# A change to a kernel

A Trainium2 kernel in Tile for eight cores. Each change is traced through the code before it is run; then its result is given, and at the end why.

## The inputs

From the reference program:

~~~python
kernel_name = 'mk_decoder_postln_d1_seqx_r8_27a9ef'
~~~

The reference program's inputs, by name, type and shape, before any split over the cores:

~~~text
x: bfloat16 [32, 128, 128]
ctx_1024: bfloat16 [32, 128, 128]
L0_attn_W_in: bfloat16 [512, 128]
L0_attn_conv_w: bfloat16 [256, 1, 4]
L0_attn_conv_b: bfloat16 [256]
L0_attn_W_x: bfloat16 [96, 256]
L0_attn_W_dt: bfloat16 [256, 64]
L0_attn_b_dt: bfloat16 [256]
L0_attn_A_log: bfloat16 [256, 16]
L0_attn_D_skip: bfloat16 [256]
L0_attn_W_out: bfloat16 [128, 256]
L0_xattn_W_Q: bfloat16 [128, 128]
L0_xattn_W_K: bfloat16 [128, 128]
L0_xattn_W_V: bfloat16 [128, 128]
L0_xattn_W_O: bfloat16 [128, 128]
L0_ffn_w_red: bfloat16 [128, 16]
L0_ffn_wg: bfloat16 [8, 16]
L0_ffn_w1: bfloat16 [8, 128, 512]
L0_ffn_b1: bfloat16 [8, 512]
L0_ffn_w2: bfloat16 [8, 512, 128]
L0_ffn_b2: bfloat16 [8, 128]
~~~

## The kernel

This version passes the check below. Lines that stand in the diff are not repeated here, as marked.

~~~python
from concourse import bass, mybir
# ... lines 2 to 7 stand in the diff
OP = mybir.AluOpType
# ... lines 9 to 14 stand in the diff
        "ctx_1024": (ALL, None, None),
        "L0_attn_W_dt": (ALL, None),
        "L0_attn_b_dt": (ALL,),
        "L0_attn_A_log": (ALL, None),
        "L0_attn_D_skip": (ALL,),
    }
def kernel(tc, ins, outs):
# ... lines 22 to 46 stand in the diff
        SY.dma_start(out=wz[:], in_=ins["L0_attn_W_in"][256:512, :].rearrange("(c e) d -> e c d", c=2))
        wo_m = tl("wo_m", [128, 256], BF)
        SY.dma_start(out=wo_m[:], in_=ins["L0_attn_W_out"][:, :])
# ... lines 50 to 89 stand in the diff
        mask = tl("mask", [128, 4, 32])
        G.memset(mask[:], 1.0)
        G.affine_select(out=mask[:], in_=mask[:], compare_op=OP.is_ge, fill=0.0, base=0,
# ... lines 93 to 232 stand in the diff
                for j in range(4):
# ... lines 234 to 244 stand in the diff
                for h in range(8):
                    T.matmul(ps[:, 0, 2, :], id16[:], ee[:, h // 2, h % 2, :], start=(h == 0), stop=(h == 7),
                             skip_group_check=True)
                ls = sa.tile([128, 128], F32, name="ls")
                S.activation(ls[:], ps[:, 0, 2, :], AF.Ln)
                ri = sa.tile([128, 1, 128], F16, name="ri")
                S.activation(ri[:, 0, :], ls[:], AF.Exp, scale=-1.0)
                at = sa.tile([128, 8, 128], F16, name="at")
                V.tensor_tensor(out=at[:], in0=ee[:].rearrange("p j g q -> p (j g) q"),
                                in1=ri[:].to_broadcast([128, 8, 128]), op=OP.mult)
                for hh in range(8):
                    j, g = hh // 2, hh % 2
# ... lines 257 to 320 stand in the diff
            V.tensor_reduce(out=su[:], in_=le[:], axis=AX.X, op=OP.add)
            sc = tl("sc", [128, 4])
            V.reciprocal(out=sc[:], in_=su[:])
# ... lines 324 to 343 stand in the diff
        mv = tl("mv", [128, 4, 2])
        for i in range(4):
            V.bn_stats(out=st[:, i, :], in_=acc[:, i, :])
            V.bn_aggr(out=mv[:, i, :], in_=st[:, i, :])
        ve = tl("ve", [128, 4])
        V.tensor_scalar(out=ve[:], in0=mv[:, :, 1], scalar1=1e-5, scalar2=None, op0=OP.add)
        hf = tl("hf", [128, 4])
        V.memset(hf[:], -0.5)
        r3 = tl("r3", [128, 4])
        G.tensor_tensor(out=r3[:], in0=ve[:], in1=hf[:], op=OP.pow)
        mine = tl("mine", [128, 4, 128], BF)
        for i in range(4):
            V.tensor_scalar(out=mine[:, i, :], in0=acc[:, i, :], scalar1=mv[:, i, 0:1], scalar2=r3[:, i:i + 1],
                            op0=OP.subtract, op1=OP.mult)
# ... lines 358 to 362 stand in the diff
~~~

## The check

Each version is built for the chip and then run in the instruction-level simulator with its race detector on. The run must end, and the outputs must be finite and agree with the reference within bounds. A version can fail by a data race, a semaphore race, a deadlock, NaN or inf, wrong values, a read of memory that it has not written, or a refusal by the build. The simulator fills memory that was never written with NaN and refuses most reads of bytes that still belong to an earlier tile. Tile gives a tile its slot at its first write; tiles of one tag take their slots in the order in which the code first writes them, while other ready work may be reordered; a deadlock over slots is found when the kernel is built.

## Change 1, to the kernel above

~~~diff
--- before.py
+++ after.py
@@ -2,6 +2,7 @@
 from concourse.masks import make_identity
 from concourse.kernels.custom_comms.mesh import tile_mesh_allgather_device
 F32 = mybir.dt.float32
+F32R = mybir.dt.float32r
 BF = mybir.dt.bfloat16
 F16 = mybir.dt.float16
 AF = mybir.ActivationFunctionType
@@ -9,6 +10,7 @@
 AX = mybir.AxisListType
 GROUPS = [list(range(8))]
 ALL = ("core_a", "core_b", "hbm")
+LNEXP = "natural_log_exp_and_others"
 def input_shard_spec():
     return {
         "x": (ALL, None, None),
@@ -22,25 +24,22 @@
     nc = tc.nc
     out = outs[0]
     V, S, G, T, SY = nc.vector, nc.scalar, nc.gpsimd, nc.tensor, nc.sync
+    def after(a, b):
+        tc.add_manual_dep(a.ins, b.ins.name,
+                          mybir.DependencyInfo(mybir.DependencyClass.NoSync, mybir.DependencyReason.DATA),
+                          reason="order")
     with tc.sbuf_pool(name="sb", bufs=1) as sb:
         def tl(name, shape, dt=F32):
             return sb.tile(shape, dt, name=name)
-        S.preload_act_table_set("natural_log_exp_and_others")
+        pre = S.preload_act_table_set(LNEXP)
         wx = tl("wx", [64, 256], BF)
         SY.dma_start(out=wx[:], in_=ins["L0_attn_W_x"][0:64, :])
+        wd = tl("wd", [32, 65], BF)
+        SY.dma_start(out=wd[:, 0:64], in_=ins["L0_attn_W_dt"][:, :])
         wbc = tl("wbc", [128, 2, 256], BF)
-        for i in range(2):
-            for k in range(8):
-                (SY if i == 0 else S).dma_start(
-                    out=wbc[16 * k:16 * k + 16, i, :],
-                    in_=ins["L0_attn_W_x"][64 + 16 * i:80 + 16 * i, :])
-        wd = tl("wd", [32, 65], BF)
-        G.dma_start(out=wd[:, 0:64], in_=ins["L0_attn_W_dt"][:, :])
-        G.dma_start(out=wd[:, 64:65], in_=ins["L0_attn_b_dt"][:].unsqueeze(1))
-        al = tl("al", [4, 128], BF)
-        G.dma_start(out=al[:], in_=ins["L0_attn_A_log"][:, :].rearrange("(g a) n -> g (a n)", g=4))
-        dsk = tl("dsk", [32, 1], BF)
-        G.dma_start(out=dsk[:], in_=ins["L0_attn_D_skip"][:].unsqueeze(1))
+        src = ins["L0_attn_W_x"][64:96, :]
+        SY.dma_start(out=wbc[:], in_=bass.AP(tensor=src.tensor, offset=src.offset,
+                                             ap=[[0, 8], [256, 16], [4096, 2], [1, 256]]))
         xin = tl("xin", [128, 4, 128], BF)
         SY.dma_start(out=xin[:], in_=ins["x"][:, :, :].rearrange("b t d -> t b d"))
         wz = tl("wz", [128, 2, 128], BF)
@@ -50,40 +49,19 @@
         cin = tl("cin", [128, 4, 128], BF)
         SY.dma_start(out=cin[:], in_=ins["ctx_1024"][:, :, :].rearrange("b t d -> t b d"))
         wqkvo = tl("wqkvo", [128, 4, 128], BF)
-        for i, n in enumerate("QKVO"):
+        for i, n in enumerate("KVQO"):
             SY.dma_start(out=wqkvo[:, i, :], in_=ins["L0_xattn_W_" + n][:, :])
-        wred = tl("wred", [128, 16], BF)
-        SY.dma_start(out=wred[:], in_=ins["L0_ffn_w_red"][:, :])
-        wg = tl("wg", [8, 16], BF)
-        SY.dma_start(out=wg[:], in_=ins["L0_ffn_wg"][:, :])
-        b1 = tl("b1", [8, 512], BF)
-        SY.dma_start(out=b1[:], in_=ins["L0_ffn_b1"][:, :])
-        b2 = tl("b2", [1, 8, 128], BF)
-        SY.dma_start(out=b2[:], in_=ins["L0_ffn_b2"][:, :].unsqueeze(0))
         w1 = tl("w1", [128, 8, 512], BF)
         SY.dma_start(out=w1[:], in_=ins["L0_ffn_w1"][:, :, :].rearrange("e d f -> d e f"))
         w2 = tl("w2", [128, 8, 4, 128], BF)
         SY.dma_start(out=w2[:], in_=ins["L0_ffn_w2"][:, :, :].rearrange("e (p c) d -> p e c d", c=4))
-        idf = tl("idf", [128, 128])
-        make_identity(nc, idf[:])
         idb = tl("idb", [128, 128], BF)
-        V.tensor_copy(out=idb[:], in_=idf[:])
-        nid = tl("nid", [128, 128], BF)
-        V.tensor_scalar(out=nid[:], in0=idf[:], scalar1=-1.0, scalar2=None, op0=OP.mult)
-        cen = tl("cen", [128, 128], BF)
-        V.tensor_scalar(out=cen[:], in0=idf[:], scalar1=-1.0 / 128, scalar2=None, op0=OP.add)
-        one_f = tl("one_f", [32, 128])
-        V.memset(one_f[:], 1.0)
-        ones16 = tl("ones16", [128, 128], F16)
-        V.memset(ones16[:], 1.0)
-        id16 = tl("id16", [128, 128], F16)
-        V.tensor_copy(out=id16[:], in_=idf[:])
-        avg = tl("avg", [128, 128], BF)
-        V.memset(avg[:], 1.0 / 128)
-        onesb = tl("onesb", [1, 128], BF)
-        V.memset(onesb[:], 1.0)
-        eps = tl("eps", [128, 1])
-        V.memset(eps[:], 1e-5)
+        make_identity(nc, idb[:])
+        G.dma_start(out=wd[:, 64:65], in_=ins["L0_attn_b_dt"][:].unsqueeze(1))
+        al = tl("al", [4, 128], BF)
+        G.dma_start(out=al[:], in_=ins["L0_attn_A_log"][:, :].rearrange("(g a) n -> g (a n)", g=4))
+        dsk = tl("dsk", [1, 32], BF)
+        G.dma_start(out=dsk[:], in_=ins["L0_attn_D_skip"][:].unsqueeze(0))
         tio = tl("tio", [128, 128])
         G.iota(tio[:], pattern=[[1, 128]], base=0, channel_multiplier=0,
                allow_small_or_imprecise_dtypes=True)
@@ -93,140 +71,224 @@
                         pattern=[[128, 4], [-16, 32]], channel_multiplier=1)
         G.affine_select(out=mask[:], in_=mask[:], compare_op=OP.is_ge, fill=0.0, base=15,
                         pattern=[[-128, 4], [16, 32]], channel_multiplier=-1)
-        vpad = tl("vpad", [128, 4, 8, 128], F16)
-        G.memset(vpad[:], 0.0)
-        wqp = tl("wqp", [128, 2, 4, 32])
-        V.memset(wqp[:], 0.0)
+        tri = tl("tri", [128, 128])
+        G.memset(tri[:], 1.0)
+        G.affine_select(out=tri[:], in_=tri[:], compare_op=OP.is_ge, fill=0.0, base=0,
+                        pattern=[[1, 128]], channel_multiplier=-1)
+        wred = tl("wred", [128, 16], BF)
+        G.dma_start(out=wred[:], in_=ins["L0_ffn_w_red"][:, :])
+        wg = tl("wg", [8, 16], BF)
+        G.dma_start(out=wg[:], in_=ins["L0_ffn_wg"][:, :])
+        b1 = tl("b1", [8, 512], BF)
+        G.dma_start(out=b1[:], in_=ins["L0_ffn_b1"][:, :])
+        b2 = tl("b2", [1, 8, 128], BF)
+        G.dma_start(out=b2[:], in_=ins["L0_ffn_b2"][:, :].unsqueeze(0))
+        e0 = tl("e0", [1, 128], BF)
+        V.memset(e0[:], 0.0)
+        V.memset(e0[:, 0:1], 1.0)
+        eps = tl("eps", [128, 1])
+        V.memset(eps[:], 1e-5)
+        dl = tl("dl", [65, 2], BF)
+        V.memset(dl[64:65, 0:1], 1.0)
+        V.memset(dl[64:65, 1:2], 0.0)
+        avg = tl("avg", [128, 128], BF)
+        V.memset(avg[:], 1.0 / 128)
+        onesb = tl("onesb", [1, 128], BF)
+        V.memset(onesb[:], 1.0)
+        wqp = tl("wqp", [128, 2, 4, 32], F32R)
+        V.memset(wqp[:].bitcast(F32), 0.0)
         wkp = tl("wkp", [128, 2, 4, 32], BF)
         V.memset(wkp[:], 0.0)
-        with tc.psum_pool(name="pa", bufs=1) as pa:
-            dl = tl("dl", [65, 1])
-            V.memset(dl[64:65, :], 1.0)
-            V.tensor_reduce(out=dl[0:64, :], in_=wx[:], axis=AX.X, op=OP.add)
-            bc = tl("bc", [128, 2])
-            V.tensor_reduce(out=bc[:], in_=wbc[:], axis=AX.X, op=OP.add)
-            bcp = tl("bcp", [128, 1])
-            V.tensor_tensor(out=bcp[:], in0=bc[:, 0:1], in1=bc[:, 1:2], op=OP.mult)
-            pwd = pa.tile([65, 32], BF, name="pwd")
-            T.transpose(pwd[:], wd[:], idb[0:32, 0:32])
-            wdt = tl("wdt", [65, 32, 16])
-            V.tensor_copy(out=wdt[:], in_=pwd[:].unsqueeze(2).to_broadcast([65, 32, 16]))
-            pal = pa.tile([128, 4], BF, name="pal")
-            T.transpose(pal[:], al[:], idb[0:4, 0:4])
-            ea = tl("ea", [128, 4])
-            S.activation(ea[:], pal[:], AF.Exp)
-            pt = pa.tile([128, 4], F32, name="pt")
-            for g in range(4):
-                T.matmul(pt[:, g:g + 1], wdt[:, 8 * g:8 * g + 8, :], dl[:], start=True, stop=True)
-            nab = tl("nab", [128, 4])
-            S.activation(nab[:], pt[:], AF.Abs)
-            ex = tl("ex", [128, 4])
-            S.activation(ex[:], nab[:], AF.Exp, scale=-1.0)
-            l1 = tl("l1", [128, 4])
-            S.activation(l1[:], ex[:], AF.Ln, bias=1.0)
-            de = tl("de", [128, 4])
-            V.scalar_tensor_tensor(out=de[:], in0=pt[:], scalar=0.0, in1=l1[:], op0=OP.max, op1=OP.add)
-            nde = tl("nde", [128, 4])
-            V.tensor_scalar(out=nde[:], in0=de[:], scalar1=-1.0, scalar2=None, op0=OP.mult)
-            aa = tl("aa", [128, 4])
-            V.scalar_tensor_tensor(out=aa[:], in0=ea[:], scalar=1e30, in1=nde[:], op0=OP.min, op1=OP.mult)
-            wv_ = tl("wv_", [128, 4])
-            V.tensor_scalar(out=wv_[:], in0=de[:], scalar1=bcp[:], scalar2=None, op0=OP.mult)
-            lw = tl("lw", [128, 4, 32])
-            V.tensor_tensor(out=lw[:], in0=mask[:], in1=wv_[:].unsqueeze(2).to_broadcast([128, 4, 32]), op=OP.mult)
-            pw = tl("pw", [128, 4, 128])
-            pu = pa.tile([32, 128], F32, name="pu")
-            for g in range(4):
-                S.activation(pw[:, g, :], tio[:], AF.Exp, scale=aa[:, g:g + 1])
-                T.matmul(pu[:], lw[:, g, :], pw[:, g, :], start=(g == 0), stop=(g == 3))
-            dsf = tl("dsf", [32, 1])
-            V.tensor_copy(out=dsf[:], in_=dsk[:])
-            ymine = tl("ymine", [32, 128])
-            V.tensor_tensor_scan(out=ymine[:], data0=one_f[:], data1=pu[:], initial=dsf[:], op0=OP.mult, op1=OP.add)
-            yall = tl("yall", [32, 8, 128])
-            tile_mesh_allgather_device(tc, yall[:], ymine[:], "R p f -> S p R f", replica_groups=GROUPS)
+        pm_cm = tc.psum_pool(name="pm", bufs=1)
+        pm = pm_cm.__enter__()
+        def bank(name, shape, dt=F32):
+            return pm.tile(shape, dt, name=name, tag="s", bufs=6)
+        def bank2(name, shape, dt=F32):
+            return pm.tile(shape, dt, name=name, tag="d", bufs=1)
+        dlf = tl("dlf", [64, 1])
+        V.tensor_reduce(out=dlf[:], in_=wx[:], axis=AX.X, op=OP.add)
+        V.tensor_copy(out=dl[0:64, 0:1], in_=dlf[:])
+        V.tensor_tensor(out=dl[0:64, 1:2], in0=dlf[:], in1=dl[0:64, 0:1], op=OP.subtract)
+        pwd = bank("pwd", [65, 32], BF)
+        T.transpose(pwd[:], wd[:], idb[0:32, 0:32])
+        wdt = tl("wdt", [65, 32], BF)
+        V.tensor_copy(out=wdt[:], in_=pwd[:])
+        pal = bank("pal", [128, 4], BF)
+        T.transpose(pal[:], al[:], idb[0:4, 0:4])
+        ea = tl("ea", [128, 4])
+        a_ea = S.activation(ea[:], pal[:], AF.Exp)
+        nea = tl("nea", [128, 4])
+        V.tensor_scalar(out=nea[:], in0=ea[:], scalar1=1e30, scalar2=-1.0, op0=OP.min, op1=OP.mult)
+        pt = bank("pt", [128, 4])
+        for g in range(4):
+            for k in range(2):
+                T.matmul(pt[:, g:g + 1], wdt[:, 8 * g:8 * g + 8].unsqueeze(2).to_broadcast([65, 8, 16]),
+                         dl[:, k:k + 1], start=(k == 0), stop=(k == 1))
+        tm = tl("tm", [128, 4])
+        V.tensor_scalar(out=tm[:], in0=pt[:], scalar1=30.0, scalar2=None, op0=OP.min)
+        ex = tl("ex", [128, 4])
+        S.activation(ex[:], tm[:], AF.Exp)
+        l1 = tl("l1", [128, 4])
+        S.activation(l1[:], ex[:], AF.Ln, bias=1.0)
+        de = tl("de", [128, 4])
+        V.tensor_tensor(out=de[:], in0=pt[:], in1=l1[:], op=OP.max)
+        aa = tl("aa", [128, 4])
+        V.tensor_tensor(out=aa[:], in0=nea[:], in1=de[:], op=OP.mult)
+        bc = tl("bc", [128, 2])
+        V.tensor_reduce(out=bc[:], in_=wbc[:], axis=AX.X, op=OP.add)
+        bcp = tl("bcp", [128, 1])
+        V.tensor_tensor(out=bcp[:], in0=bc[:, 0:1], in1=bc[:, 1:2], op=OP.mult)
+        wv_ = tl("wv_", [128, 4])
+        V.tensor_scalar(out=wv_[:], in0=de[:], scalar1=bcp[:], scalar2=None, op0=OP.mult)
+        lw = tl("lw", [128, 4, 32])
+        V.tensor_tensor(out=lw[:], in0=mask[:], in1=wv_[:].unsqueeze(2).to_broadcast([128, 4, 32]), op=OP.mult)
+        lwh = tl("lwh", [128, 4, 32], BF)
+        V.tensor_copy(out=lwh[:], in_=lw[:])
+        lwl = tl("lwl", [128, 4, 32], BF)
+        V.tensor_tensor(out=lwl[:], in0=lw[:], in1=lwh[:], op=OP.subtract)
+        pw = tl("pw", [128, 4, 128], F16)
+        pu = bank("pu", [128, 32])
+        for g in range(4):
+            a_p = S.activation(pw[:, g, :], tio[:], AF.Exp, scale=aa[:, g:g + 1])
+        T.matmul(pu[:], e0[:], dsk[:], start=True, stop=False)
+        for g in range(4):
+            T.matmul(pu[:], pw[:, g, :], lwh[:, g, :], start=False, stop=False)
+            T.matmul(pu[:], pw[:, g, :], lwl[:, g, :], start=False, stop=(g == 3))
+        umine = tl("umine", [128, 32])
+        V.tensor_copy(out=umine[:], in_=pu[:])
+        uall = tl("uall", [128, 8, 32])
+        tile_mesh_allgather_device(tc, uall[:], umine[:], "R p f -> S p R f", replica_groups=GROUPS)
+        wgf = tl("wgf", [8, 16])
+        V.tensor_copy(out=wgf[:], in_=wg[:])
+        wsq = tl("wsq", [8, 16])
+        V.tensor_tensor(out=wsq[:], in0=wgf[:], in1=wgf[:], op=OP.mult)
+        wss = tl("wss", [8, 1])
+        V.tensor_reduce(out=wss[:], in_=wsq[:], axis=AX.X, op=OP.add)
+        wn = tl("wn", [8, 1])
+        V.tensor_scalar(out=wn[:], in0=wss[:], scalar1=1e-8, scalar2=None, op0=OP.max)
+        wl = tl("wl", [8, 1])
+        S.activation(wl[:], wn[:], AF.Ln)
+        wr = tl("wr", [8, 1])
+        a_wr = S.activation(wr[:], wl[:], AF.Exp, scale=-0.5)
+        wgn = tl("wgn", [8, 16])
+        V.tensor_scalar(out=wgn[:], in0=wgf[:], scalar1=wr[:], scalar2=None, op0=OP.mult)
+        px = bank("px", [128, 512], BF)
+        for b in range(4):
+            T.transpose(px[:, 128 * b:128 * b + 128], xin[:, b, :], idb[:])
         xT = tl("xT", [128, 512], BF)
+        V.tensor_copy(out=xT[:], in_=px[:])
+        pwz = bank("pwz", [128, 2, 128], BF)
+        for c in range(2):
+            T.transpose(pwz[:, c, :], wz[:, c, :], idb[:])
+        wzT = tl("wzT", [128, 2, 128], BF)
+        V.tensor_copy(out=wzT[:], in_=pwz[:])
+        pz = bank2("pz", [128, 2, 512])
+        for c in range(2):
+            T.matmul(pz[:, c, :], wzT[:, c, :], xT[:], start=True, stop=True)
+        sz = tl("sz", [128, 2, 512])
+        a_sz = S.activation(sz[:], pz[:], AF.Silu)
+        for a in (a_p, a_ea, a_wr):
+            after(a_sz, a)
+        pre2 = S.preload_act_table_set(LNEXP)
+        after(pre2, a_sz)
+        cen = tl("cen", [128, 128], BF)
+        V.tensor_scalar(out=cen[:], in0=idb[:], scalar1=-1.0 / 128, scalar2=None, op0=OP.add)
+        idf = tl("idf", [128, 128])
+        V.tensor_copy(out=idf[:], in_=idb[:])
+        nid = tl("nid", [128, 128], BF)
+        V.tensor_scalar(out=nid[:], in0=idb[:], scalar1=-1.0, scalar2=None, op0=OP.mult)
+        id16 = tl("id16", [128, 128], F16)
+        V.tensor_copy(out=id16[:], in_=idb[:])
+        vpad = tl("vpad", [128, 4, 8, 128], F16)
+        G.memset(vpad[:].bitcast(F32), 0.0)
+        pq = bank("pq", [128, 3, 128], BF)
+        for i in range(3):
+            T.transpose(pq[:, i, :], wqkvo[:, i, :], idb[:])
+        V.tensor_copy(out=wkp[:, :, :, 0:16], in_=pq[:, 0, :].rearrange("p (g j i) -> p g j i", g=2, j=4))
+        wvT = tl("wvT", [128, 128], BF)
+        V.tensor_copy(out=wvT[:], in_=pq[:, 1, :])
+        V.tensor_scalar(out=wqp[:, :, :, 0:16], in0=pq[:, 2, :].rearrange("p (g j i) -> p g j i", g=2, j=4),
+                        scalar1=0.25, scalar2=None, op0=OP.mult)
+        pct = bank("pct", [128, 512], BF)
+        for b in range(4):
+            T.transpose(pct[:, 128 * b:128 * b + 128], cin[:, b, :], idb[:])
         cT = tl("cT", [128, 512], BF)
-        wzT = tl("wzT", [128, 2, 128], BF)
-        woc = tl("woc", [128, 2, 128])
-        wvT = tl("wvT", [128, 128], BF)
-        wocx = tl("wocx", [128, 128])
-        sz = tl("sz", [128, 2, 512])
+        V.tensor_copy(out=cT[:], in_=pct[:])
+        pwo = bank("pwo", [128, 3, 128])
+        for c in range(2):
+            T.matmul(pwo[:, c, :], wo_m[:, 128 * c:128 * c + 128], cen[:], start=True, stop=True)
+        T.matmul(pwo[:, 2, :], wqkvo[:, 3, :], cen[:], start=True, stop=True)
+        woc = tl("woc", [128, 3, 128])
+        V.tensor_copy(out=woc[:], in_=pwo[:])
+        pk = bank2("pk", [128, 2, 512])
         kT = tl("kT", [128, 2, 512], F16)
-        with tc.psum_pool(name="pb", bufs=1) as pb:
-            px = pb.tile([128, 512], BF, name="px")
-            for b in range(4):
-                T.transpose(px[:, 128 * b:128 * b + 128], xin[:, b, :], idb[:])
-            V.tensor_copy(out=xT[:], in_=px[:])
-            pwz = pb.tile([128, 2, 128], BF, name="pwz")
+        for g in range(2):
+            T.matmul(pk[:, g, :], wkp[:, g, :, :], cT[:], start=True, stop=True)
+        S.copy(kT[:, 0, :], pk[:, 0, :])
+        V.tensor_copy(out=kT[:, 1, :], in_=pk[:, 1, :])
+        pv = bank("pv", [128, 4, 8, 16])
+        for b in range(4):
+            T.matmul(pv[:, b, :, :], cT[:, 128 * b:128 * b + 128], wvT[:], start=True, stop=True)
+        vd = vpad[:].rearrange("p b h d -> p (b h d)")
+        vd = bass.AP(tensor=vd.tensor, offset=vd.offset, ap=[vd.ap[0], [1024, 4], [144, 8], [1, 16]])
+        S.copy(vd, pv[:])
+        pgt = bank("pgt", [128, 64])
+        T.transpose(pgt[0:16, 0:8], wgn[:], idf[0:8, 0:8])
+        wgT = tl("wgT", [16, 8])
+        V.tensor_copy(out=wgT[:], in_=pgt[0:16, 0:8])
+        pwr = bank("pwr", [16, 128], BF)
+        T.transpose(pwr[:], wred[:], idb[:])
+        wrT = tl("wrT", [16, 128])
+        V.tensor_copy(out=wrT[:], in_=pwr[:])
+        pgm = bank("pgm", [128, 8])
+        T.matmul(pgm[:], wrT[:], wgT[:], start=True, stop=True)
+        gm = tl("gm", [128, 8])
+        V.tensor_copy(out=gm[:], in_=pgm[:])
+        pb1 = bank("pb1", [128, 4, 8], BF)
+        for c in range(4):
+            T.transpose(pb1[:, c, :], b1[:].rearrange("e (p c) -> e p c", c=4)[:, :, c], idb[0:8, 0:8])
+        b1T = tl("b1T", [128, 8, 4])
+        V.tensor_copy(out=b1T[:].rearrange("p e c -> p c e"), in_=pb1[:])
+        py = bank("py", [128, 2, 128])
+        for c in range(2):
+            T.matmul(py[:, c, :], uall[:, 4 * c:4 * c + 4, :], tri[:], start=True, stop=True)
+        gT = tl("gT", [128, 2, 2, 2, 128])
+        x1 = tl("x1", [128, 512])
+        qT = tl("qT", [128, 2, 512], F16)
+        p1s, pqs, lns = [], [], []
+        for h in range(2):
+            hs = slice(256 * h, 256 * h + 256)
+            p1 = bank("p1%d" % h, [128, 256])
+            T.matmul(p1[:], cen[:], xT[:, hs], start=True, stop=False)
             for c in range(2):
-                T.transpose(pwz[:, c, :], wz[:, c, :], idb[:])
-            V.tensor_copy(out=wzT[:], in_=pwz[:])
-            pz = pb.tile([128, 2, 512], F32, name="pz")
+                V.tensor_tensor(out=gT[:, h, c, :, :], in0=sz[:, c, hs].rearrange("p (b t) -> p b t", b=2),
+                                in1=py[:, c, :].unsqueeze(1).to_broadcast([128, 2, 128]), op=OP.mult)
             for c in range(2):
-                T.matmul(pz[:, c, :], wzT[:, c, :], xT[:], start=True, stop=True)
-            S.activation(sz[:], pz[:], AF.Silu)
-            S.preload_act_table_set("natural_log_exp_and_others")
-            pwo = pb.tile([128, 3, 128], F32, name="pwo")
-            for c in range(2):
-                T.matmul(pwo[:, c, :], wo_m[:, 128 * c:128 * c + 128], cen[:], start=True, stop=True)
-            T.matmul(pwo[:, 2, :], wqkvo[:, 3, :], cen[:], start=True, stop=True)
-            V.tensor_copy(out=woc[:], in_=pwo[:, 0:2, :])
-            V.tensor_copy(out=wocx[:], in_=pwo[:, 2, :])
-            pq = pb.tile([128, 3, 128], BF, name="pq")
-            for i in range(3):
-                T.transpose(pq[:, i, :], wqkvo[:, i, :], idb[:])
-            V.tensor_scalar(out=wqp[:, :, :, 0:16], in0=pq[:, 0, :].rearrange("p (g j i) -> p g j i", g=2, j=4),
-                            scalar1=0.25, scalar2=None, op0=OP.mult)
-            V.tensor_copy(out=wkp[:, :, :, 0:16], in_=pq[:, 1, :].rearrange("p (g j i) -> p g j i", g=2, j=4))
-            V.tensor_copy(out=wvT[:], in_=pq[:, 2, :])
-            pc = pb.tile([128, 512], BF, name="pc")
-            for b in range(4):
-                T.transpose(pc[:, 128 * b:128 * b + 128], cin[:, b, :], idb[:])
-            V.tensor_copy(out=cT[:], in_=pc[:])
-        with tc.psum_pool(name="pc", bufs=1) as pb:
-            pk = pb.tile([128, 2, 512], F32, name="pk")
+                T.matmul(p1[:], woc[:, c, :], gT[:, h, c, :, :], start=False, stop=(c == 1))
+            p1s.append(p1)
+        for h in range(2):
+            sq = tl("sq%d" % h, [128, 256], BF)
+            a_sq = S.activation(sq[:], p1s[h][:], AF.Square)
+            c1r = tl("c1r%d" % h, [128, 256], F32R)
+            V.tensor_copy(out=c1r[:], in_=p1s[h][:])
+            pvr = bank("pvr%d" % h, [128, 256])
+            T.matmul(pvr[:], avg[:], sq[:], start=True, stop=True)
+            pqq = bank("pqq%d" % h, [128, 2, 256])
             for g in range(2):
-                T.matmul(pk[:, g, :], wkp[:, g, :, :], cT[:], start=True, stop=True)
-            S.copy(kT[:], pk[:])
-            pv = pb.tile([128, 4, 8, 16], F32, name="pv")
-            for b in range(4):
-                T.matmul(pv[:, b, :, :], cT[:, 128 * b:128 * b + 128], wvT[:], start=True, stop=True)
-            for b in range(4):
-                vd = vpad[:, b, :, :].rearrange("p h d -> p (h d)")
-                vd = bass.AP(tensor=vd.tensor, offset=vd.offset, ap=[vd.ap[0], [144, 8], [1, 16]])
-                V.tensor_copy(out=vd, in_=pv[:, b, :, :])
-            py = pb.tile([128, 2, 128], F32, name="py")
-            for r in range(8):
-                T.matmul(py[32 * (r % 4):32 * (r % 4) + 32, r // 4, :], idf[0:32, 0:32], yall[:, r, :],
-                         start=True, stop=True)
-            gT = tl("gT", [128, 2, 4, 128])
-            for c in range(2):
-                V.tensor_tensor(out=gT[:, c, :, :], in0=sz[:, c, :].rearrange("p (b t) -> p b t", b=4),
-                                in1=py[:, c, :].unsqueeze(1).to_broadcast([128, 4, 128]), op=OP.mult)
-            p1 = pb.tile([128, 512], F32, name="p1")
-            T.matmul(p1[:], cen[:], xT[:], start=True, stop=False)
-            for c in range(2):
-                T.matmul(p1[:], woc[:, c, :], gT[:, c, :, :], start=False, stop=(c == 1))
-            sq = tl("sq", [128, 512], BF)
-            S.activation(sq[:], p1[:], AF.Square)
-            pvr = pb.tile([128, 512], F32, name="pvr")
-            T.matmul(pvr[:], avg[:], sq[:], start=True, stop=True)
-            lnv = tl("lnv", [128, 512])
-            S.activation(lnv[:], pvr[:], AF.Ln, bias=eps[:])
-            rs = tl("rs", [128, 512])
-            S.activation(rs[:], lnv[:], AF.Exp, scale=-0.5)
-            x1 = tl("x1", [128, 512])
-            V.tensor_tensor(out=x1[:], in0=p1[:], in1=rs[:], op=OP.mult)
-        qT = tl("qT", [128, 2, 512], F16)
-        with tc.psum_pool(name="pd", bufs=1) as pb:
-            pqq = pb.tile([128, 2, 512], F32, name="pqq")
-            for g in range(2):
-                T.matmul(pqq[:, g, :], wqp[:, g, :, :], x1[:], start=True, stop=True)
-            S.copy(qT[:, 0, :], pqq[:, 0, :])
-            V.tensor_copy(out=qT[:, 1, :], in_=pqq[:, 1, :])
+                T.matmul(pqq[:, g, :], wqp[:, g, :, :], c1r[:], start=True, stop=True)
+            lnv = tl("lnv%d" % h, [128, 256])
+            a_ln = S.activation(lnv[:], pvr[:], AF.Ln, bias=eps[:])
+            after(a_ln, pre2)
+            rs = tl("rs%d" % h, [128, 1, 256])
+            S.activation(rs[:, 0, :], lnv[:], AF.Exp, scale=-0.5)
+            V.tensor_tensor(out=qT[:, :, 256 * h:256 * h + 256], in0=pqq[:], in1=rs[:].to_broadcast([128, 2, 256]),
+                            op=OP.mult)
+            V.tensor_tensor(out=x1[:, 256 * h:256 * h + 256], in0=p1s[h][:], in1=rs[:, 0, :], op=OP.mult)
+        pm_cm.__exit__(None, None, None)
         cx = tl("cx", [128, 512])
-        with tc.psum_pool(name="pe", bufs=2) as pe, tc.sbuf_pool(name="sa", bufs=2) as sa:
+        x2 = tl("x2", [128, 512])
+        x2b = tl("x2b", [128, 512], BF)
+        with tc.psum_pool(name="pe", bufs=2, reuse_waits="tile") as pe, tc.sbuf_pool(name="sa", bufs=3) as sa:
             for b in range(4):
                 bs = slice(128 * b, 128 * b + 128)
                 ps = pe.tile([128, 4, 4, 128], F32, name="ps")
@@ -234,11 +296,11 @@
                     for g in range(2):
                         T.matmul(ps[:, j, g, :], kT[32 * j:32 * j + 32, g, bs], qT[32 * j:32 * j + 32, g, bs],
                                  start=(g == 0), stop=False, skip_group_check=True)
-                m1 = sa.tile([128, 4, 128], BF, name="m1")
-                V.tensor_reduce(out=m1[:, 0:1, :], in_=ps[:, :, 0:2, :].rearrange("p j g q -> p q j g"),
+                m1 = sa.tile([128, 1, 128], BF, name="m1")
+                V.tensor_reduce(out=m1[:], in_=ps[:, :, 0:2, :].rearrange("p j g q -> p q j g"),
                                 axis=AX.XY, op=OP.max)
                 for j in range(4):
-                    T.matmul(ps[:, j, 0:2, :], nid[:], m1[:, 0:1, :].to_broadcast([128, 2, 128]),
+                    T.matmul(ps[:, j, 0:2, :], nid[:], m1[:].to_broadcast([128, 2, 128]),
                              start=False, stop=True, skip_group_check=True)
                 ee = sa.tile([128, 4, 2, 128], F16, name="ee")
                 S.activation(ee[:], ps[:, :, 0:2, :], AF.Exp)
@@ -257,64 +319,34 @@
                     T.matmul(ps[:, 1, 2, :], vpad[:, b, g * 4 + j, :], at[:, hh, :], start=(hh == 0),
                              stop=(hh == 7), skip_group_check=True)
                 S.copy(cx[:, bs], ps[:, 1, 2, :])
-        x2 = tl("x2", [128, 512])
-        x2b = tl("x2b", [128, 512], BF)
-        b1T = tl("b1T", [128, 8, 4])
+                if b % 2 == 1:
+                    hs = slice(128 * b - 128, 128 * b + 128)
+                    po = ps[:, 2, 2:4, :].rearrange("p a q -> p (a q)")
+                    pv2 = ps[:, 3, 2:4, :].rearrange("p a q -> p (a q)")
+                    T.matmul(po, woc[:, 2, :], cx[:, hs], start=True, stop=True, skip_group_check=True)
+                    p2 = sa.tile([128, 256], F32, name="p2")
+                    V.tensor_tensor(out=p2[:], in0=po, in1=x1[:, hs], op=OP.add)
+                    sq2 = sa.tile([128, 256], BF, name="sq2")
+                    S.activation(sq2[:], p2[:], AF.Square)
+                    T.matmul(pv2, avg[:], sq2[:], start=True, stop=True, skip_group_check=True)
+                    lnv2 = sa.tile([128, 256], F32, name="lnv2")
+                    S.activation(lnv2[:], pv2, AF.Ln, bias=eps[:])
+                    S.activation(po, lnv2[:], AF.Exp, scale=-0.5)
+                    V.tensor_tensor(out=x2[:, hs], in0=p2[:], in1=po, op=OP.mult)
+                    V.tensor_copy(out=x2b[:, hs], in_=x2[:, hs])
+        x2v = x2[:].rearrange("d (p i) -> d i p", i=4)
         gte = tl("gte", [128, 4, 8])
         acc = tl("acc", [128, 4, 128])
-        with tc.psum_pool(name="pf", bufs=1) as pb:
-            pwt = pb.tile([16, 8], F32, name="pwt")
-            wgf = tl("wgf", [8, 16])
-            V.tensor_copy(out=wgf[:], in_=wg[:])
-            wsq = tl("wsq", [8, 16])
-            V.tensor_tensor(out=wsq[:], in0=wgf[:], in1=wgf[:], op=OP.mult)
-            wss = tl("wss", [8, 1])
-            V.tensor_reduce(out=wss[:], in_=wsq[:], axis=AX.X, op=OP.add)
-            wn = tl("wn", [8, 1])
-            V.tensor_scalar(out=wn[:], in0=wss[:], scalar1=1e-8, scalar2=None, op0=OP.max)
-            wl = tl("wl", [8, 1])
-            S.activation(wl[:], wn[:], AF.Ln)
-            wr = tl("wr", [8, 1])
-            S.activation(wr[:], wl[:], AF.Exp, scale=-0.5)
-            wgn = tl("wgn", [8, 16])
-            V.tensor_scalar(out=wgn[:], in0=wgf[:], scalar1=wr[:], scalar2=None, op0=OP.mult)
-            T.transpose(pwt[:], wgn[:], idf[0:8, 0:8])
-            wgT = tl("wgT", [16, 8])
-            V.tensor_copy(out=wgT[:], in_=pwt[:])
-            pwr = pb.tile([16, 128], BF, name="pwr")
-            T.transpose(pwr[:], wred[:], idb[:])
-            wrT = tl("wrT", [16, 128])
-            V.tensor_copy(out=wrT[:], in_=pwr[:])
-            pgm = pb.tile([128, 8], F32, name="pgm")
-            T.matmul(pgm[:], wrT[:], wgT[:], start=True, stop=True)
-            gm = tl("gm", [128, 8])
-            V.tensor_copy(out=gm[:], in_=pgm[:])
-            pb1 = pb.tile([128, 4, 8], BF, name="pb1")
-            for c in range(4):
-                T.transpose(pb1[:, c, :], b1[:].rearrange("e (p c) -> e p c", c=4)[:, :, c], idb[0:8, 0:8])
-            V.tensor_copy(out=b1T[:].rearrange("p e c -> p c e"), in_=pb1[:])
-            po = pb.tile([128, 512], F32, name="po")
-            T.matmul(po[:], wocx[:], cx[:], start=True, stop=True)
-            p2 = tl("p2", [128, 512])
-            V.tensor_tensor(out=p2[:], in0=po[:], in1=x1[:], op=OP.add)
-            sq2 = tl("sq2", [128, 512], BF)
-            S.activation(sq2[:], p2[:], AF.Square)
-            pv2 = pb.tile([128, 512], F32, name="pv2")
-            T.matmul(pv2[:], avg[:], sq2[:], start=True, stop=True)
-            lnv2 = tl("lnv2", [128, 512])
-            S.activation(lnv2[:], pv2[:], AF.Ln, bias=eps[:])
-            S.activation(pv2[:], lnv2[:], AF.Exp, scale=-0.5)
-            V.tensor_tensor(out=x2[:], in0=p2[:], in1=pv2[:], op=OP.mult)
-            V.tensor_copy(out=x2b[:], in_=x2[:])
+        with tc.psum_pool(name="pf", bufs=1, reuse_waits="tile") as pb:
             plg = pb.tile([128, 4, 8], F32, name="plg")
             for i in range(4):
-                T.matmul(plg[:, i, :], x2[:, 128 * i:128 * i + 128], gm[:], start=True, stop=True)
+                T.matmul(plg[:, i, :], x2v[:, i, :], gm[:], start=True, stop=True)
             mx = tl("mx", [128, 4])
             V.tensor_reduce(out=mx[:], in_=plg[:], axis=AX.X, op=OP.max)
             lm = tl("lm", [128, 4, 8])
             V.tensor_tensor(out=lm[:], in0=plg[:], in1=mx[:].unsqueeze(2).to_broadcast([128, 4, 8]), op=OP.subtract)
             le = tl("le", [128, 4, 8])
-            S.activation(le[:], lm[:], AF.Exp)
+            a_le = S.activation(le[:], lm[:], AF.Exp)
             oh = tl("oh", [128, 4, 8])
             V.tensor_scalar(out=oh[:], in0=lm[:], scalar1=0.0, scalar2=None, op0=OP.is_equal)
             su = tl("su", [128, 4])
@@ -324,20 +356,22 @@
             V.tensor_tensor(out=gte[:], in0=oh[:], in1=sc[:].unsqueeze(2).to_broadcast([128, 4, 8]), op=OP.mult)
             pxt = pb.tile([128, 4, 128], F32, name="pxt")
             for i in range(4):
-                T.transpose(pxt[:, i, :], x2[:, 128 * i:128 * i + 128], idf[:])
+                T.transpose(pxt[:, i, :], x2v[:, i, :], idf[:])
             V.tensor_copy(out=acc[:], in_=pxt[:])
-        with tc.psum_pool(name="pg", bufs=1) as pg, tc.sbuf_pool(name="sg", bufs=2) as sg:
+        with tc.psum_pool(name="pg", bufs=1, reuse_waits="tile") as pg, tc.sbuf_pool(name="sg", bufs=2) as sg:
             for e in range(8):
                 h = sg.tile([128, 4, 512], BF, name="h")
+                hv = h[:].rearrange("f c (p i) -> f c i p", i=4)
                 for c in range(4):
                     ph = pg.tile([128, 512], F32, name="ph", bufs=4)
                     T.matmul(ph[:], w1[:, e, :].rearrange("p (f c) -> p f c", c=4)[:, :, c], x2b[:], start=True, stop=True)
-                    S.activation(h[:, c, :], ph[:], AF.Gelu, bias=b1T[:, e, c:c + 1])
+                    a_g = S.activation(h[:, c, :], ph[:], AF.Gelu, bias=b1T[:, e, c:c + 1])
+                    after(a_g, a_le)
                 for i in range(4):
                     pyy = pg.tile([128, 128], F32, name="pyy", bufs=4)
                     T.matmul(pyy[:], onesb[:], b2[:, e, :], start=True, stop=False)
                     for c in range(4):
-                        T.matmul(pyy[:], h[:, c, 128 * i:128 * i + 128], w2[:, e, c, :], start=False, stop=(c == 3))
+                        T.matmul(pyy[:], hv[:, c, i, :], w2[:, e, c, :], start=False, stop=(c == 3))
                     V.scalar_tensor_tensor(out=acc[:, i, :], in0=pyy[:], scalar=gte[:, i, e:e + 1], in1=acc[:, i, :],
                                            op0=OP.mult, op1=OP.add)
         st = tl("st", [128, 4, 6])
@@ -358,5 +392,5 @@
         every = tl("every", [128, 8, 512], BF)
         tile_mesh_allgather_device(tc, every[:], mine[:].rearrange("p b d -> p (b d)"), "R p f -> S p R f",
                                    replica_groups=GROUPS)
-        SY.dma_start(out=out[:, :, :].rearrange("(r b) t d -> t r b d", r=8),
-                     in_=every[:].rearrange("p r (b d) -> p r b d", b=4))
+        SY.dma_start(out=out[:, :, :].rearrange("b t d -> (b t d)").rearrange("(r p f) -> p r f", r=8, p=128),
+                     in_=every[:])
~~~

### Trace

1. Hunks in order.
 - Header: `F32R`, `LNEXP`, and the helper `after`.
 - Loads: `wbc` in one DMA with a hand-built source, `wd` split over two queues, `dsk` now [1,32], weights in order "KVQO", small ffn loads on the Pool queue.
 - Constants: `idb` built directly, `idf`/`nid`/`cen`/`id16` moved later, `tri`, `e0` and a [65,2] `dl` added, `wqp` in F32R, `one_f` and `ones16` removed.
 - PSUM: pools pa to pd become `pm`, tag "s" with 6 slots and tag "d" with 1.
 - State-space part: `pu` is [128,32], the scan becomes a `tri` matmul, and the gathered tile is `uall` [128,8,32].
 - Normalisation: halves of 256 columns, with q scaled after its matmul.
 - Attention: `m1` shrinks, `sa` bufs 3, and the output projection moves into the loop at odd b.
 - Experts: tokens regrouped through `x2v` and `hv`, and the output DMA reshaped. `reuse_waits="tile"` appears on three pools.

2. `wbc` source: `ap=[[0, 8], [256, 16], [4096, 2], [1, 256]]` from row 64. For partition 16k+n and i, the old row was 64+16i+n. The new offset is 256n+4096i, and 4096 = 16*256, so the row is the same. The last element, n=15, i=1, is row 95. The source has 8*16*2*256 = 65536 elements, as has [128,2,256]. The destination keeps partitions in dim 0; the source is DRAM and may repeat. Whether the builder accepts source dims 8,16 against a destination dim of 128 is not visible, so some risk stays.

3. `dl`: are all 65 rows of both columns written? Row 64 gets 1.0 and 0.0 by memset, and rows 0 to 63 get hi and `dlf - hi`. Yes. `wdt` is [65,32], and `wdt[:, 8g:8g+8]` broadcast by 16 gives 128 stationary columns in (a n) order, as the old copied tile had. For each g the k=0 matmul starts and k=1 stops, and only then does g+1 start in that bank. Clearing bits leaves finished columns' data, so g=0 survives. The reduction goes to the F32 `dlf`, which avoids a low-precision sum.

4. Softplus: the old form was max(x,0)+ln(1+exp(-|x|)); the new one is `max(pt, l1)` with l1 = ln(1+exp(min(x,30))). For x<30, l1 is at least x up to rounding. For x>30, x wins and softplus equals x to fp32. Exp(30) is finite. `aa` = -min(ea,1e30)*de, the same product.

5. The scan: `pu[t,ch]` sums pw[k,t]*(lwh+lwl)[k,ch] over g, plus e0[t]*dsk[ch]. `e0` is 1 only at t=0. The start flag is on the e0 matmul and the stop on the lwl matmul of g=3. `tri` keeps 1 where t - s >= 0, so `py[ch,t]` is the sum over s<=t, with dsk included for every t. This equals the scan with initial dsk. Stationary `uall[:, 4c:4c+4, :]` gives channels 128c+32r'+ch, where the old code put rank r at 32*(r%4), half r//4. These match. `pw` is F16 in [0,1], about 5e-4 relative error, and lw as hi+lo loses little. An F16 stationary with a BF moving operand is new; both are 2-byte floats. The Trainium skill does not say that such a pair is refused, which is not proof that the builder takes it.

6. Slots of `pm`: 6 plus one two-bank tile is 8 banks. Sizes: `pqq` 2*256*4 = 2048, `pv` 4*8*16*4 = 2048, `pwo` 1536, `pz` and `pk` 4096 each. Each "s" tile fits a bank. First-write order of "s" is pwd, pal, pt, pu, px, pwz, pq, pct, pwo, pv, pgt, pwr, pgm, pb1, py, p10, p11, pvr0, pqq0, pvr1, pqq1. Can the tail lock? At pvr1 the live set can be py, p10, p11, pvr0, pqq0, pvr1, which is six. pqq1 needs one release. `py` is free once the four gT products ran, and these are needed by the ends of p10 and p11, before `sq0` and `sq1`. No reader of py waits for pqq1. Middle: pq takes a slot after pwd's copy to `wdt`, which waits on nothing later. `pk` takes the "d" slot after `a_sz` has read pz.

7. Manual edges: `after(a_sz, a)` makes the Silu follow a_p, a_ea and a_wr, `pre2` follows a_sz, and a_ln follows pre2. Does any of a_p, a_ea, a_wr need something behind the Silu? a_p needs `aa` from pt, a_wr needs `wg`, and a_ea needs `pal`. None reads `sz` or needs pk. `a_g` after `a_le` follows the data flow, since le needs only plg. No cycle. `pre2.ins` requires the preload to return an instruction; the printed lines do not show this.

8. Weights "KVQO": wkp from `pq[:, 0]`, wvT from 1, wqp from 2, and O at `wqkvo[:, 3, :]`. All agree. `woc` now holds three planes, with plane 2 replacing `wocx`.

9. F32R: `wqp[:].bitcast(F32)` is zeroed, then columns 0:16 are written as F32R, and `c1r` is written as F32R. Both operands share the dtype. Could a builder rule about rounding producers object to the F32 memset? Zero is exact in any rounding, so values are safe; acceptance is not visible. q = (W·c1)*rs equals W·(c1*rs), because avg makes rs equal on all partitions. `qT[:, :, 256h:...]` covers 512 columns over h=0,1, and x1 likewise.

10. Same-bank readers: `a_sq` on ScalarE and the `c1r` copy on VectorE read one bank of p1. Tile serializes two engines on a bank of one tensor, so this collision closes. `S.copy(kT[:, 0..])` and the VectorE copy of pk[:, 1] use different banks.

11. `vpad`: the bitcast memset covers all 4096 F16, then `vd` has steps 1024 for b and 144 for h. For b=1,h=2 the element is 1024+288 = 1024+2*128+32, the old place. The last is 3072+1008+15 = 4095, in bounds.

12. Attention tail, b=1: hs = 0:256; b=3: 256:512. `po` is bank 2, columns 256 to 511 of ps, and `pv2` the same columns of bank 3. The start flag clears bits over bank 2; is a group open there? The score groups of that bank ended with the nid matmuls, read by `ee`, on which `at`, ps[:,1,2,:], `cx` and hence the po matmul depend. Closed. The later sums use banks 0 and 1. cx of b-1 and b are both copied before. po is read by p2, then overwritten by Exp, which depends on sq2 and thus on p2; tracked too. Each VectorE op has at most one PSUM input. ps is 4 banks by 2 bufs, 8 in all.

13. Experts: x2v picks token 4p+i for group i, column p. `gte`, `acc` and `hv[:, c, i, :]` use the same pairing. mine[p,i,d] sits at f = 128i+d, and output flat (4p+i)*128+d = 512p+f, with rank stride 65536 = four batches of 128*128. The output DMA matches `every`.

14. Removed names: `one_f`, `ones16`, `wocx`, `yall` and `dsf` have no remaining reader. `idf` is written before `pgt` and pxt; `id16` and `nid` before attention. `sa` at three bufs adds some KiB, far from 208 KiB beside tiles of 8 KiB at most.

15. Correction to step 3: the broadcast stationary has a zero inner step within one partition row, which stays inside dim-0 partition rules; it is legal as an element step.

16. Weighing: arithmetic, layout, slots and order all close. The riskiest new access is `po` in a bank of ps that held scores, closed by the chain from `ee` through `cx[:, hs]`. Open, beside step 7's `.ins`, are only builder acceptances: F16 with BF, the F32 memset behind an F32R operand, and the DMA's unequal dims. Should one fail, it would be a refusal by the build. The forecast is a pass.

Verdict before the run: it passes the check (chance of passing: 77 in 100).

### Result

The version was refused by the build.

~~~text
AssertionError: matmul: the stationary operand (lhsT) lowers to [[32, 65], [1, 8], [0, 16]], which must be a [K, M] pattern with exactly one free dimension (got 3 dims including the partition dim); slice or rearrange lhsT so its free dims merge (the compiler back end: "RHS AP can only have one free dimension")
~~~

## Trying a fix

The message prints the stationary operand as [[32, 65], [1, 8], [0, 16]]: 65 partitions of a 32-element row, then 8 channels at step 1, each repeated 16 times at step 0. Only `wdt[:, 8 * g:8 * g + 8].unsqueeze(2).to_broadcast([65, 8, 16])` has these dims. Steps 1 and 0 cannot merge into one free dimension of 128. The change shrank `wdt` from [65, 32, 16] to [65, 32] and moved the broadcast into the matmul. Steps 3 and 15 of the trace passed it by checking count and partitions alone. A repair must supply 128 columns at one step. Expanding in the copy out of `pwd` does so, since VectorE takes the broadcast input, and it keeps the bf16 pair in `dl`. The printed slices of `uall`, `wkp`, `x2v`, `hv` and `w1` each merge or have one free dim, so none needs mending.

~~~diff
--- before.py
+++ after.py
@@ -112,6 +112,6 @@
         pwd = bank("pwd", [65, 32], BF)
         T.transpose(pwd[:], wd[:], idb[0:32, 0:32])
-        wdt = tl("wdt", [65, 32], BF)
-        V.tensor_copy(out=wdt[:], in_=pwd[:])
+        wdt = tl("wdt", [65, 32, 16], BF)
+        V.tensor_copy(out=wdt[:], in_=pwd[:].unsqueeze(2).to_broadcast([65, 32, 16]))
         pal = bank("pal", [128, 4], BF)
         T.transpose(pal[:], al[:], idb[0:4, 0:4])
@@ -123,5 +123,5 @@
         for g in range(4):
             for k in range(2):
-                T.matmul(pt[:, g:g + 1], wdt[:, 8 * g:8 * g + 8].unsqueeze(2).to_broadcast([65, 8, 16]),
+                T.matmul(pt[:, g:g + 1], wdt[:, 8 * g:8 * g + 8, :],
                          dl[:, k:k + 1], start=(k == 0), stop=(k == 1))
         tm = tl("tm", [128, 4])
~~~

The slice of `wdt` now has steps 16 and 1 with counts 8 and 16, which merge to [1, 128], in the same (a n) order. The tile grows to 1024 bytes per partition, and the slot order of `pm` stays as it was. Hidden behind the first refusal may be others: F16 `pw` with BF `lwh`, the F32R operands of `pqq`, or a deadlock over the six slots. These remain the main risk, so a pass is likely but not sure. Chance of passing: 70 in 100.

The patched version was refused by the build.

~~~text
ValueError: Unable to balance aps with more than 3 dims for APs wbc_102 and L0_attn_W_x with shapes [128, 2, 1, 256] and [8, 16, 2, 256]; aps [[512, 128], [256, 2], [1, 1], [1, 256]] and [[0, 8], [256, 16], [4096, 2], [1, 256]]
Generated at kernel.py:41
ant_traceback:   File "test.py", line 543, in test_kernel
_ret = kernel(tc, ins, outs)
File "kernel.py", line 41, in kernel
SY.dma_start(out=wbc[:], in_=bass.AP(tensor=src.tensor, offset=src.offset,
I-103:  SP DMACopy out=[sym_ap(wbc_102)] in=[sym_ap(L0_attn_W_x)] queue=qSPDynamicHW mode=Copy oob_is_err=True cce_op=AluOpType.bypass single_packet=False ant_dge_precooked=False  update:S[DMAHW2_88]+=16 layer=timed_kernel
~~~

### A second try, on top of the first

The matmul message is gone, so the first cause held; a refusal it hid now shows, the open point of step 2. The message gives `wbc` as [[512, 128], [256, 2], [1, 1], [1, 256]] and `L0_attn_W_x` as [[0, 8], [256, 16], [4096, 2], [1, 256]]. Both hold 65536 elements, but 8 repeats at step 0 and 16 rows at step 256 do not merge into one dim of 128, so the hand-built source needs four dims, and the message refuses more than 3. A repair must supply equal outer dims while leaving partitions in dim 0. Splitting by i instead would leave 128 against 8 and 16. One DMA per repeat k pairs 16 partitions with 16 rows, 2 halves and 256 columns. The output DMA has matching dims 128, 8, 512.

~~~diff
--- before.py
+++ after.py
@@ -38,7 +38,7 @@
         SY.dma_start(out=wd[:, 0:64], in_=ins["L0_attn_W_dt"][:, :])
         wbc = tl("wbc", [128, 2, 256], BF)
-        src = ins["L0_attn_W_x"][64:96, :]
-        SY.dma_start(out=wbc[:], in_=bass.AP(tensor=src.tensor, offset=src.offset,
-                                             ap=[[0, 8], [256, 16], [4096, 2], [1, 256]]))
+        for k in range(8):
+            SY.dma_start(out=wbc[16 * k:16 * k + 16, :, :],
+                         in_=ins["L0_attn_W_x"][64:96, :].rearrange("(i n) d -> n i d", i=2))
         xin = tl("xin", [128, 4, 128], BF)
         SY.dma_start(out=xin[:], in_=ins["x"][:, :, :].rearrange("b t d -> t b d"))
~~~

Each DMA now has the dims 16, 2, 256 on both sides, within three. The eight destinations cover partitions 0 to 127 once, and row 64 + 16i + n lands at partition 16k + n, half i, as before the change. Both halves of each block now come in one DMA, so eight replace the old sixteen. The risk left is a refusal or fault further on: the F32R operands, F16 with BF, or the slots of `pm`. A pass is more likely than not. Chance of passing: 70 in 100.

The patched version passed the check.

The run confirms both operand repairs, together and in the simulator; the patched version was not run on a chip. It cures both faults and gives up the single `wbc` load and the compact `wdt`. Not so: "checking count and partitions alone", as step 3 also checked (a n) order; "must supply equal outer dims", as the limit is three dims. Splitting by i would give a source of `[[0, 8], [256, 16], [1, 256]]`, within that limit.

## Why change 1 failed

Two free dimensions merge only if the outer step equals the inner step times the inner count; here that product is 0, so the stationary operand keeps two where the message allows one. Before the change the repetition was copied out, and the slice merged. The second rule, also from a message, is that a DMA's balanced patterns may have at most three dims. The old loads, one per block of 16 partitions and half, stayed within it.

On a chip. The build refuses this version, so no program exists and nothing reaches a chip.

The trace in hindsight. Step 3 went wrong: it accepted "broadcast by 16 gives 128 stationary columns" after checking the count and the (a n) order, not the steps. Step 15 made it worse by declaring the zero step "legal as an element step". The partition rule it leaned on says nothing of how many free dimensions a stationary operand may have.

Step 16 named three open acceptances and missed the operand that was refused first. One of the three, the DMA of step 2, was a real fault and was refused next; its four source dims could be counted from the printed `ap`. The F16 stationary `pw` with `lwh`, and the F32 memset of `wqp`, stand unchanged in the patched version, so neither is refused. Step 7's `.ins` doubt also closes, since `after(pre2, a_sz)` remains. Step 7 also says that the order of `a_g` after `a_le` follows the data flow, but Gelu reads nothing made by `a_le`; the edge adds that order, without a cycle.

To carry over. When a change replaces a materialised matmul operand by a broadcast view, write out the [step, count] pairs of the stationary operand and test that its free dimensions merge into one. A column count of 128 does not show it. Count the dims of a DMA's two patterns too, above all where the source is hand-built: an equal element count does not show that the two patterns balance within three dims.
